# A change to a kernel

A Trainium2 kernel in raw Bass. Each change is traced through the code before it is run; then its result is given, and at the end why.

## The inputs

From the reference program:

~~~python
kernel_name = 'mk_decoder_preln_d2_seqx_r8_8fcdd1'
~~~

The reference program's inputs, by name, type and shape:

~~~text
x: float32 [2, 256, 512]
ctx_4096: float32 [2, 512, 512]
L0_xattn_x1_scale: float32 [1]
L0_xattn_x1_zp: float32 [1]
L0_xattn_x2_scale: float32 [1]
L0_xattn_x2_zp: float32 [1]
L0_ffn_w_gate: float32 [1376, 512]
L0_ffn_w_up: float32 [1376, 512]
L0_ffn_w_down: float32 [512, 1376]
L1_attn_freqs_cos: float32 [1, 64]
L1_attn_freqs_sin: float32 [1, 64]
L1_attn_wq: float32 [4096, 512]
L1_attn_wk: float32 [1024, 512]
L1_attn_wv: float32 [1024, 512]
L1_attn_wo: float32 [512, 4096]
L1_attn_k_cache: float32 [128, 32, 8, 128]
L1_attn_v_cache: float32 [128, 32, 8, 128]
L1_attn_block_idx: int32 [16]
L1_xattn_Wq: float32 [1536, 512]
L1_xattn_Wk: float32 [384, 512]
L1_xattn_Wv: float32 [384, 512]
L1_xattn_Wo: float32 [512, 1536]
L1_ffn_gate_w: float32 [512, 8]
L1_ffn_expert_w: float32 [8, 512, 512]
~~~

## The kernel

This version passes the check below. Parts that the changes do not touch are left out, as marked.

~~~python
from contextlib import ExitStack
import numpy as np
import concourse.bass as bass
from concourse import mybir
F32, BF16, U32, I32 = mybir.dt.float32, mybir.dt.bfloat16, mybir.dt.uint32, mybir.dt.int32
U16 = mybir.dt.uint16
F8, FR = mybir.dt.float8e4, mybir.dt.float32r
ALU, ACT, AX = mybir.AluOpType, mybir.ActivationFunctionType, mybir.AxisListType
P = 128
B, S, D = 2, 256, 512
TOK = B * S
RT = TOK // P
KT = D // P
CTX = 512
TOPK = int(np.log(D))
LAGS = TOPK - 1
HALF = D // 2 + 1
MX = 32
INTER = 1376
IT = -(-INTER // P)
IP = IT * P
ROUND = 1.5 * 2.0 ** 23
EXPONENT = 0x7F800000
EXPONENT16 = 0x7F80
TINY = 2.0 ** -100
# ... lines 26 to 30 left out
KK = KEYS // P
# ... lines 32 to 49 left out
def decoder_kernel(nc, x, ctx, ctx_t, qscale, wgu, wd, dft, idft, nyq, freqs, wq1, wk1, wv1, wo1,
                   kcache, vcache, block_idx, wq2, wk2, wv2, wo2, gate_w, expert_w, out):
    es = ExitStack()
    with es:
# ... lines 54 to 57 left out
        X = sb("X", [P, RT, D])
        h_base = nc.sbuf_base
        H = sb("H", [P, RT, D])
# ... lines 61 to 64 left out
        identf = sb("identf", [P, P])
# ... lines 66 to 69 left out
        stats = sb("stats", [P, RT, 6])
        mean_var = sb("mean_var", [P, RT, 2])
        neg_mean = sb("neg_mean", [P, RT])
        parts2 = sb("parts2", [P, RT, D // 64])
        var_eps = sb("var_eps", [P, RT])
        rstd = sb("rstd", [P, RT])
# ... lines 76 to 79 left out
        dzs = sb("dzs", [P, 2])
        dconst = sb("dconst", [P, 1])
        rowsum = sb("rowsum", [P, RT])
# ... lines 83 to 93 left out
        blkinv = sb("blkinv", [P, IP // MX])
        blkscale = sb("blkscale", [P, IP // MX])
# ... lines 96 to 125 left out
        KNH = parts_at("KNH", base2 + 16384, 2048).rearrange("p (g t) -> p g t", g=KV1)
# ... lines 127 to 134 left out
        G = [at(offset, LAGS * D).rearrange("p (i f) -> p i f", i=LAGS) for offset in (23808, 38144, 0, 11520)]
        DG = [at(34048, 1024), at(21760, 512)]
        KC = at(0, 4096).rearrange("p (b g t) -> p b g t", b=NSEL, g=KV1)
        KN = at(16384, 2048).rearrange("p (g t) -> p g t", g=KV1)
# ... lines 139 to 153 left out
        idle = EV0[:, 0, CTX // P:KK, :].rearrange("p k c -> p (k c)")
# ... lines 155 to 175 left out
        HQ = at(65536, 2048, BF16).rearrange("p (r f) -> p r f", r=RT)
        IQT = at(69632, IP, BF16).rearrange("p (k t) -> p k t", k=IT)
        H8 = at(72448, D, F8)
        HQ_COPY = at(42240, 2048, BF16).rearrange("p (r f) -> p r f", r=RT)
        WGU = at(106688, KT * 2 * IP, BF16).rearrange("p (k c) -> p k c", k=KT)
        WD = at(106688 + KT * 2 * IP * 2, IT * D, BF16).rearrange("p (k o) -> p k o", k=IT)
        WQ = at(86016, 2048).rearrange("p (j k c) -> p j k c", j=GH, k=KT)
        WO = at(94208, 2048).rearrange("p (j o) -> p j o", j=GH)
        QTH = parts_at("QTH", base + 102400, 2048).rearrange("p (j t) -> p j t", j=GH)
# ... lines 185 to 203 left out
        QT = at(133120, 2048).rearrange("p (j t) -> p j t", j=GH)
        KCL = parts_at("KCL", base, 4096).rearrange("p (b g t) -> p b g t", b=NSEL, g=KV1)
        KNL = parts_at("KNL", base + 16384, 2048).rearrange("p (g t) -> p g t", g=KV1)
# ... lines 207 to 209 left out
        QTL = parts_at("QTL", base + 133120, 2048).rearrange("p (j t) -> p j t", j=GH)
        HTL = parts_at("HTL", h_base, 2048).rearrange("p (k t) -> p k t", k=KT)
        OTL = parts_at("OTL", ht_base, 2048).rearrange("p (j t) -> p j t", j=GH)
        PS = es.enter_context(nc.psum_tensor("PS", [P, 8, 512], F32))
        def bank(n):
            return PS[:, n, :]
# ... lines 216 to 224 left out
        names = """x_in qs_in dft_in freqs_in gw_in bidx_in ctxn_in ctxt_in ew_in wx_in0 wx_in1 wx_in2 wx_in3 kc_in vc_in
            wq_rounded cn_scaled cn_clipped
            vn_out0 vn_out1 vr_in v_hi v_ready pt_hi w2_in w2_hi w2_ready
            ek_in spilled kch_ready kcl_ready w_hi w_ready ht_hi ht_lo q_raw q_hi ot_hi exw_hi exw_ready
            wkv_in wo_in exw_in0 exw_in1 h2_out out_done
# ... lines 230 to 236 stand in the diff
            ot_half ot_half_hi ot_half_ev q_moved ot_moved q_psum q_cos q_ready vn_psum vn_ev
            sc_ready nmax_ready exp_done rsum_ready pn_ready pt_psum pt_out1 pt_out0 ot_psum ot_ev
            y_psum y_added
            lg_psum lg_diff lg_exp me_psum me_added""".split()
        s = {n: sem(n) for n in names}
# ... lines 242 to 248 left out
        NCH = IT
        CHUNKS = [2 * D] * NCH + [IP] * (D // P)
        CONTEXT_AT = {0: (0,), 2: (1, 2), 3: (3,), 4: (4,), 5: (5,), 6: (6,), 7: (7,), 13: (8, 9)}
        CONTEXT_LATE = ((10, 11, 12), (13, 14, 15))
        TAPS_AT = {9: 0, 10: 1, 11: 2, 12: 3}
        KPAIRS = KV1 // 2
        def weight_chunk(c):
            return WX[c % 4][:, 0:CHUNKS[c]]
        def chunk_blocks(c):
            return (2, D // MX) if c < NCH else (1, IP // MX)
        def interleaved(ap, c):
            t, _ = chunk_blocks(c)
            return ap.rearrange("p (t e b) -> p t e b", t=t, e=MX)
        def tops(c):
            n, (t, _) = CHUNKS[c], chunk_blocks(c)
            half, quarter = (top_scratch[int(c >= NCH)][:, a:b] for a, b in ((0, n // 2), (n // 2, 3 * n // 4)))
            return [ap.rearrange("p (t e b) -> p t e b", t=t, e=MX >> i + 1) for i, ap in enumerate((half, quarter))]
# ... lines 266 to 268 left out
        def repeated(ap, c):
            t, b = chunk_blocks(c)
            return of_blocks(ap, c).unsqueeze(2).broadcast_to([P, t, MX, b])
# ... lines 272 to 291 left out
        def blocks(ap, n):
            return ap.rearrange("p (b e) -> p b e", e=MX)
        def spread(ap, nb):
            return ap[:, 0:nb].unsqueeze(2).broadcast_to([P, nb, MX])
        block = es.enter_context(nc.Block())
        @block.sync
        def _(sp):
            def load_chunk(c):
                if c >= 4:
                    sp.wait_ge(s["wq_rounded"], c - 3)
                dst = weight_chunk(c)
                if c < NCH:
                    src = wgu[c * 2 * P:(c + 1) * 2 * P, :].rearrange("(t p) f -> p t f", p=P)
                    dst = dst.rearrange("p (t f) -> p t f", t=2)
                else:
                    src = wd[(c - NCH) * P:(c - NCH + 1) * P, :]
                sp.dma_start(dst, src).then_inc(s[f"wx_in{c % 4}"], 16)
            load_chunk(0)
            sp.dma_start(X[:], x.rearrange("(r p) f -> p r f", p=P)).then_inc(s["x_in"], 16)
# ... lines 311 to 322 left out
            sp.wait_ge(s["h_ready"], RT)
# ... lines 324 to 326 left out
            for n in range(1, 4):
                load_chunk(n + 1)
                sp.wait_ge(s["cn_used"], n)
# ... lines 330 to 424 left out
            sp.wait_ge(s["b_psum"], RT)
# ... lines 426 to 438 left out
            sp.wait_ge(s["down_used"], RT)
# ... lines 440 to 459 left out
            for r in range(RT):
                sp.wait_ge(s["me_added"], RT * (NEXP - 1) + r + 1)
                sp.dma_start(out[r * P:(r + 1) * P, :], X[:, r, :]).then_inc(s["out_done"], 16)
            sp.wait_ge(s["out_done"], 16 * RT)
        @block.gpsimd
        def _(pool):
            pool.memset(identf[:], 0.0).then_inc(s["pool_chain"], 1)
# ... lines 467 to 479 left out
            def layer_norm(stage, halves=range(2)):
                if stage < 3:
                    pool.wait_ge(s["ln_var"], stage + 1)
                    pool.tensor_tensor(rstd[:], var_eps[:], minus_half[:], ALU.pow).then_inc(s["ln_rstd"], 1)
                    return
                for half in halves:
                    rows = slice(2 * half, 2 * half + 2)
                    pool.wait_ge(s["ln_var"], norm_steps(stage) + half + 1)
                    pool.tensor_tensor(rstd[:, rows], var_eps[:, rows], minus_half[:, rows], ALU.pow)\
                        .then_inc(s["ln_rstd"], 1)
            layer_norm(0)
            def context_quantised(n):
# ... lines 492 to 495 left out
                pool.tensor_scalar(CQ[:, n // 2, (n % 2) * 2:(n % 2) * 2 + 2, :], CN, qconst[:, 0:1], qconst[:, 1:2],
                                   ALU.mult, ALU.add).then_inc(s["cn_used"], 1)
# ... lines 498 to 502 left out
            pool.wait_ge(s["qs_ready"], 1)
# ... lines 504 to 521 left out
            def attention(first, groups, hd):
                def group(g, gg, first_group=False, last=False):
                    for u in range(UNITS):
                        pool.wait_ge(s["rsum_ready"], UNITS * gg + u + 1)
                        pool.tensor_tensor(PR[:, u % 4, :], PR[:, u % 4, :],
                                           rsum[:, u % 4:u % 4 + 1].broadcast_to([P, KEYS]),
                                           ALU.mult).then_inc(s["pn_ready"], 1)
# ... lines 529 to 561 left out
        def _(act):
            def transposed(i):
                c0 = S if i == 1 else 0
                for k in (0, 2):
                    act.wait_ge(s["ht_psum"], KT * i + k + 1)
                    act.activation(HT[:, k, c0:TOK], bank(k)[:, c0:TOK], ACT.Copy).then_inc(s["ht_act"], 1)
                if i:
                    for k in range(KT):
# ... lines 570 to 572 left out
                        act.activation(fr(HTH[:, k, :]), HT[:, k, :], ACT.Copy).then_inc(s["ht_hi"], 1)
            def squared(stage):
                act.wait_ge(s["ln_mean"], stage + 1)
# ... lines 576 to 578 left out
            def weight_hi(raw, hi, heads=1):
                act.activation(fr(hi), raw, ACT.Copy).then_inc(s["w_hi"], heads)
            def context_step(n):
                act.wait_ge(s["ectx_psum"], n + 1)
                b, m = divmod(n, 8)
                if m < 4:
                    o, i = EK0[:, m, b, 0:CTX], bank(6 + n % 2)[0:HD2, :]
                else:
                    o, i = EV0[:, b, m - 4, :], bank(6 + n % 2)[:, 0:KV2 * HD2]
                act.activation(o, i, ACT.Copy).then_inc(s["ectx_ev"], 1)
            def weight_step(w):
# ... lines 590 to 594 left out
                else:
                    d, part = divmod(w - NCH, 2)
                    k0, k1 = (0, 8) if part == 0 else (8, IT)
                    act.activation(WD[:, k0:k1, d * P:(d + 1) * P],
                                   bankb(4 + w % 2)[:, 0:(k1 - k0) * P].rearrange("p (k c) -> p k c", c=P),
                                   ACT.Copy).then_inc(s["wt_ev"], 1)
            def tap_diagonals(r):
                if r == 0:
                    act.wait_ge(s["tapw_ready"], 1)
                    act.wait_ge(s["ident"], 1)
                    act.wait_ge(s["cn_used"], 4)
# ... lines 606 to 619 left out
            def context_clipped(n):
                act.wait_ge(s["cn_scaled"], n + 1)
                act.activation(CN, CN, ACT.Identity, bias=qconst[:, 2:3]).then_inc(s["act_chain"], 1)
                act.wait_ge(s["act_chain"], 2 * n + 1)
                act.activation(CN, CN, ACT.Relu, bias=qconst[:, 3:4], scale=-1.0).then_inc(s["act_chain"], 1)
                act.wait_ge(s["act_chain"], 2 * n + 2)
                act.activation(CN, CN, ACT.Relu, bias=qconst[:, 4:5], scale=-1.0).then_inc(s["cn_clipped"], 1)
# ... lines 627 to 635 left out
            for c in range(len(CHUNKS)):
# ... lines 637 to 640 left out
                for n in CONTEXT_AT.get(c, ()):
                    context_step(n)
# ... lines 643 to 651 left out
            act.wait_ge(s["dzs_ready"], 1)
            for b in range(B):
                act.wait_ge(s["csum_psum"], b + 1)
                act.activation(CSD[:, b, :], bank(4 + b), ACT.Copy, scale=dzs[:, 0:1]).then_inc(s["csum_used"], 1)
            for n in CONTEXT_LATE[0]:
                context_step(n)
            def quantised_out(r, bk, psum, ready):
                act.wait_ge(s[psum], r + 1)
# ... lines 660 to 671 stand in the diff
                if r >= 2:
                    act.wait_ge(s["sg_free"], r - 1)
                act.activation(SG[r % 2], PS[:, 0:3, :].rearrange("p a n -> p (a n)")[:, 0:IP], ACT.Silu)\
                   .then_inc(s["tanh_ready"], 1)
            def inner_transposed(r, part):
                k0, k1 = ((0, 8), (8, IT))[part]
                act.wait_ge(s["iqt_psum"], 2 * r + part + 1)
                act.activation(IQT[:, k0:k1, :],
                               bankb(6)[:, 0:(k1 - k0) * P].rearrange("p (k c) -> p k c", c=P),
                               ACT.Copy).then_inc(s["iqt_ready"], 1)
# ... lines 682 to 684 left out
            for r in range(1, RT):
                if r == RT - 1:
                    gate_tanh(1)
                quantised_out(r, 6 + r % 2, "hqt_psum", "hqt_ready")
            def new_values_out1(n):
                act.wait_ge(s["vn_psum"], n + 1)
                if n >= 2:
# ... lines 692 to 702 stand in the diff
                if r + 2 < RT:
                    gate_tanh(r + 2)
                elif r == RT - 1:
                    new_values_out1(2)
                inner_transposed(r, 1)
                if r == 0:
                    act.wait_ge(s["spilled"], 32)
                    act.wait_ge(s["kc_in"], 16 * NSEL)
                for b in ((0,), (4,), (8, 12), ())[r]:
# ... lines 712 to 717 stand in the diff
            def rope_cos(n, table):
                act.wait_ge(s["q_psum"], n + 1)
                act.wait_ge(s["q_raw"], n)
                act.activation(QTMP, bank(B_MISC), ACT.Copy, scale=table[:, 0:1]).then_inc(s["q_cos"], 1)
            def attention(first, groups, rotated, hd, new_values_out, prepare):
                tiles = PK if first else GH
                q_out, q_hi, v_out = (Q_OUT2, Q_HI2, V_OUT2) if first else (Q_OUT, Q_HI, V_OUT)
                def queries_out(G, j):
# ... lines 726 to 728 left out
                    else:
# ... lines 730 to 732 left out
                        act.activation(QT[:, j, :], bank(B_MISC), ACT.Copy,
                                       scale=float(hd) ** -0.5).then_inc(s["q_raw"], heads_done(first, j))
                def queries_hi(G, j):
                    act.wait_ge(s["q_raw"], KPAIRS + GH * G + j + 1)
                    act.activation(fr(QTH[:, j, :]), QT[:, j, :], ACT.Copy).then_inc(s["q_hi"], heads_done(first, j))
                def head_out(G, j):
                    act.wait_ge(s["ot_psum"], GH * G + j + 1)
                    act.activation(fr(OTH[0:hd, j, :]), bank(B_OT)[0:hd, :], ACT.Copy).then_inc(s["ot_hi"], 1)
                def exps(U, slot, pair):
                    act.wait_ge(s["nmax_ready"], U + 1)
                    act.activation(PR[:, slot, :], SC[pair][:, 0:KEYS], ACT.Exp, bias=nmax[:, slot:slot + 1],
                                   accum_out=psum_exp[:, slot:slot + 1]).then_inc(s["exp_done"], 1)
                def group(g, tail, last):
                    for u in range(UNITS):
# ... lines 747 to 754 left out
                        for half in range(2):
                            act.wait_ge(s["pt_psum"], 2 * U + half + 1)
                            act.activation(fr(PTH[:, (u // 4) % 2, 3 * half:3 * half + 3, u % 4 * P:(u % 4 + 1) * P]),
                                           bank(B_PT[half])[:, 0:3 * P].rearrange("p (k c) -> p k c", k=3),
                                           ACT.Copy).then_inc(s["pt_hi"], 1)
# ... lines 760 to 771 left out
                        if not first and u == (2 if tail else 4):
                            act.wait_ge(s["vr_in"], 16 * (g + 1))
                            act.activation(fr(VSH), VS1, ACT.Copy).then_inc(s["v_hi"], 1)
                        if first and u == (3 if tail else 4):
                            for i, (a, b) in enumerate(V2_PIECES):
                                act.wait_ge(s["vr_in"], 16 * KV1 + 48 * (g - KV1) + 16 * 3)
                                act.activation(fr(VH2[:, a:b, :]), VR2[i], ACT.Copy).then_inc(s["v_hi"], 1)
# ... lines 779 to 805 left out
            for n in range(KPAIRS + GH):
# ... lines 807 to 809 left out
                act.activation(QTMP, bank(4 + n % 4), ACT.Copy,
                               scale=(rope_k if n < KPAIRS else rope_q)[:, 0:1]).then_inc(s["q_cos"], 1)
            def second_weights_hi():
# ... lines 813 to 816 left out
                act.activation(fr(WK2H), WK2, ACT.Copy).then_inc(s["w2_hi"], 1)
# ... lines 818 to 820 left out
            for h in range(KV2):
                act.activation(fr(EKH[:, h, :, 0:CTX]), EK[:, h, :, 0:CTX], ACT.Copy).then_inc(s["kch_ready"], 1)
            act.activation(fr(WV2H), WV2, ACT.Copy).then_inc(s["w2_hi"], 1)
            transposed(2)
            for n in range(KV2):
                act.wait_ge(s["vn_psum"], 4 + n + 1)
                act.activation(EK[:, n, :, CTX:KEYS], bank(n)[0:HD2, :].rearrange("p (b t) -> p b t", b=B),
                               ACT.Copy).then_inc(s["vn_ev"], 1)
# ... lines 829 to 836 left out
            def first_experts_hi():
                for e in range(2):
                    act.wait_ge(s[f"exw_in{e}"], 16)
                    act.activation(fr(EXWH[:, e]), EXW[:, e], ACT.Copy).then_inc(s["exw_hi"], 1)
# ... lines 841 to 844 left out
            def expert_hi(i, e):
                act.wait_ge(s[f"exw_in{e}"], 16 * (i + 1))
                act.activation(fr(EXWH[:, e]), EXW[:, e], ACT.Copy).then_inc(s["exw_hi"], 1)
# ... lines 848 to 851 left out
        def _(dve):
            chain = [0]
            def step(ins):
                chain[0] += 1
                ins.then_inc(s["dve_chain"], 1)
                dve.wait_ge(s["dve_chain"], chain[0])
            def layer_norm(stage, first=None, second=None):
                if stage < 3:
                    def summed(out):
                        step(dve.tensor_reduce(parts2[:], parts.rearrange("p r (b e) -> p r b e", e=8),
                                               AX.X, ALU.add))
                        step(dve.tensor_reduce(out, parts2[:], AX.X, ALU.add))
                    for r in range(RT):
                        ins = dve.tensor_reduce(parts[:, r, :], X[:, r, :].rearrange("p (b e) -> p b e", e=8),
                                                AX.X, ALU.add)
                    step(ins)
                    summed(mean_var[:, :, 0])
                    dve.tensor_scalar(neg_mean[:], mean_var[:, :, 0], -1.0 / D, None, ALU.mult)\
                       .then_inc(s["ln_mean"], 1)
                    step(dve.tensor_scalar(mean_var[:, :, 0], mean_var[:, :, 0], 1.0 / D, None, ALU.mult))
                    if first:
                        first()
                    for r in range(RT):
                        dve.wait_ge(s["ln_squared"], RT * stage + r + 1)
                        ins = dve.tensor_reduce(parts[:, r, :], H[:, r, :].rearrange("p (b e) -> p b e", e=8),
                                                AX.X, ALU.add)
                    step(ins)
                    summed(var_eps[:])
                    dve.tensor_scalar(var_eps[:], var_eps[:], 1.0 / D, 1e-5, ALU.mult, ALU.add)\
                       .then_inc(s["ln_var"], 1)
# ... lines 882 to 888 stand in the diff
                        dve.wait_ge(s["ln_rstd"], norm_steps(stage) + r // 2 + 1)
                    dve.tensor_scalar(H[:, r, :], X[:, r, :], mean_var[:, r, 0:1], rstd[:, r:r + 1],
                                      ALU.subtract, ALU.mult).then_inc(s["h_ready"], 1)
            def row_stats(stage, r):
                dve.bn_stats(stats[:, r, :], X[:, r, :]).then_inc(s["ln_stats"], 1)
                if r % 2:
                    dve.wait_ge(s["ln_stats"], RT * (stage - 3) + r + 1)
                    for i in (r - 1, r):
                        ins = dve.bn_aggr(mean_var[:, i, :], stats[:, i, :])
                    step(ins)
                    dve.tensor_scalar(var_eps[:, r - 1:r + 1], mean_var[:, r - 1:r + 1, 1], 1e-5, None, ALU.add)\
                       .then_inc(s["ln_var"], 1)
# ... lines 901 to 910 left out
            def block_scale(src, nb, down):
                step(dve.tensor_reduce(blkamax[:, 0:nb], src, AX.X, ALU.max, apply_absolute_value=True))
                a = blkamax[:, 0:nb].bitcast(U32)
                step(dve.tensor_scalar(a, a, EXPONENT, None, ALU.bitwise_and))
                step(dve.tensor_scalar(blkscale[:, 0:nb], blkamax[:, 0:nb], TINY, down, ALU.max, ALU.mult))
                step(dve.reciprocal(blkinv[:, 0:nb], blkscale[:, 0:nb]))
            def weight_exponents(c):
                dve.wait_ge(s[f"wx_in{c % 4}"], 16 * (c // 4 + 1))
                halves = weight_chunk(c).bitcast(U16).rearrange("p (n h) -> p n h", h=2)
                dve.tensor_scalar(weight_magic(c).bitcast(U16), halves[:, :, 1], EXPONENT16, None, ALU.bitwise_and)\
                   .then_inc(s["wexp_ready"], 1)
            def weight_shifted(c):
                w = weight_chunk(c)
                dve.wait_ge(s["magic_ready"], c + 1)
                dve.scalar_tensor_tensor(w, weight_magic(c), ROUND / 2, w, ALU.mult, ALU.subtract)\
                   .then_inc(s["wx_shifted"], 1)
            def weight_top(c):
# ... lines 928 to 930 left out
                dve.tensor_reduce(of_blocks(block_top[c % 2], c), tops(c)[1].rearrange("p t e b -> p t b e"),
                                  AX.X, ALU.max).then_inc(s["amax_ready"], 1)
            def weight_halves(c, i):
                src = tops(c)[0] if i else interleaved(weight_magic(c), c)
                n = MX >> i + 1
# ... lines 936 to 941 left out
            def weight_rounded(c):
# ... lines 943 to 945 left out
                dve.scalar_tensor_tensor(WQ8[:, c % 2, 0:CHUNKS[c]], weight_magic(c), ROUND / 2, weight_chunk(c),
                                         ALU.mult, ALU.subtract).then_inc(s["wq_rounded"], 1)
            def weight_least(c):
                dve.wait_ge(s["amax_ready"], c + 1)
                dve.tensor_scalar(of_blocks(block_step[c % 2], c), of_blocks(block_top[c % 2], c), 0.25, None, ALU.mult)\
# ... lines 951 to 964 left out
            def weight_step(c, begun=False):
# ... lines 966 to 978 left out
                    weight_top(c + 1)
                weight_capped(c, 1)
                if ahead:
                    weight_least(c + 1)
# ... lines 983 to 996 stand in the diff
                else:
                    q8 = q8.rearrange("p (e b) -> p e b", e=MX)
# ... lines 999 to 1005 stand in the diff
            weight_top(0)
            weight_least(0)
            weight_grid(0)
            dve.wait_ge(s["x_in"], 16)
            layer_norm(0, lambda: weight_shifted(0), lambda: weight_rounded(0))
            dve.wait_ge(s["qs_in"], 16)
            dve.reciprocal(inv_s[:], qs[:].rearrange("p (i c) -> p c i", c=2)[:, 0, :]).then_inc(s["qs_ready"], 1)
            transposed(0)
            def quantised_constants():
                step(dve.tensor_tensor(s12[:], qs[:, 0:1], qs[:, 2:3], ALU.mult))
                step(dve.tensor_scalar(dz[:], qs[:].rearrange("p (i c) -> p c i", c=2)[:, 1, :], -1.0, 128.0,
                                       ALU.mult, ALU.add))
                step(dve.tensor_scalar(dzs[:], dz[:], s12[:, 0:1], None, ALU.mult))
                dve.tensor_scalar(dconst[:], dzs[:, 0:1], dz[:, 1:2], float(D), ALU.mult, ALU.mult)\
                   .then_inc(s["dzs_ready"], 1)
                dve.wait_ge(s["dzs_ready"], 1)
            def rope_constants():
# ... lines 1023 to 1025 left out
                step(dve.tensor_scalar(rope_k[64:128, 1:2], cs[64:128, 1:2], -1.0, None, ALU.mult))
                step(dve.tensor_scalar(rope_q[:], rope_k[:], float(HD1) ** -0.5, None, ALU.mult))
# ... lines 1028 to 1033 left out
            for i in range(2):
                dve.tensor_tensor(SQ[:, i, :], SQ[:, i, :], SQ[:, i + 2, :], ALU.add).then_inc(s["power_ready"], 1)
# ... lines 1036 to 1047 left out
            step(dve.tensor_scalar(rowbase[:], rowbase[:], 2.0 * D, None, ALU.mult))
            dve.tensor_tensor(tapoff[:], top_at[:, :, 0:LAGS],
                              rowbase[:].unsqueeze(2).broadcast_to([P, RT, LAGS]), ALU.add)\
               .then_inc(s["off_ready"], 1)
            step(dve.tensor_reduce(tapm[:], tapv[:], AX.X, ALU.max))
            dve.tensor_tensor(tapv[:], tapv[:], tapm[:].unsqueeze(2).broadcast_to([P, RT, TOPK]), ALU.subtract)\
# ... lines 1054 to 1056 left out
            step(dve.tensor_reduce(tapm[:], tapw[:], AX.X, ALU.add))
            step(dve.reciprocal(tapm[:], tapm[:]))
            dve.tensor_tensor(tapw[:], tapw[:], tapm[:].unsqueeze(2).broadcast_to([P, RT, TOPK]), ALU.mult)\
# ... lines 1060 to 1062 left out
            for r in range(RT):
                dve.wait_ge(s["tap_psum"], r + 1)
                dve.tensor_tensor(X[:, r, :], X[:, r, :], bank(r), ALU.add).then_inc(s["tap_added"], 1)
            dve.wait_ge(s["tap_added"], RT)
            layer_norm(1, quantised_constants, rope_constants)
            dve.wait_ge(s["h_ready"], 2 * RT)
            for r in range(RT):
                h = H[:, r, :]
                step(dve.tensor_scalar(h, h, inv_s[:, 0:1], qs[:, 1:2], ALU.mult, ALU.add))
# ... lines 1072 to 1081 stand in the diff
                dve.scalar_tensor_tensor(X[:, r, :], H[:, r, :], rowsum[:, r:r + 1], X[:, r, :],
# ... lines 1083 to 1095 stand in the diff
                dve.wait_ge(s["tanh_ready"], r + 1)
                dve.wait_ge(s["up_psum"], r + 1)
                sg = SG[r % 2]
                dve.tensor_tensor(sg, sg, PS[:, 3:6, :].rearrange("p a n -> p (a n)")[:, 0:IP], ALU.mult)\
                   .then_inc(s["up_used"], 1)
                dve.wait_ge(s["up_used"], r + 1)
                if r == RT - 1:
                    normalised(3, (0, 1))
# ... lines 1104 to 1115 stand in the diff
                dve.scalar_tensor_tensor(dst[0:64, :], bank(bk)[64:128, :], table[64:128, 1:2], QTMP[0:64, :],
                                         ALU.mult, ALU.add)
                dve.scalar_tensor_tensor(dst[64:128, :], bank(bk)[0:64, :], table[0:64, 1:2], QTMP[64:128, :],
                                         ALU.mult, ALU.add).then_inc(s["q_raw"], 1)
            def split_rows(n, lo, raw, hi, heads=1):
# ... lines 1121 to 1124 left out
            def attention(first, groups, rotated, hd, last_queries, prepare):
                tiles = PK if first else GH
                q_out, q_split, v_out = (Q_OUT2, Q_SPLIT2, V_OUT2) if first else (Q_OUT, Q_SPLIT, V_OUT)
                def row_max(U, slot, pair):
                    dve.wait_ge(s["sc_ready"], U + 1)
                    dve.tensor_reduce(nmax[:, slot:slot + 1], SC[pair][:, 0:KEYS], AX.X, ALU.max, negate=True)\
                       .then_inc(s["nmax_ready"], 1)
                def row_sum(U, slot):
                    dve.wait_ge(s["exp_done"], U + 1)
                    dve.reciprocal(rsum[:, slot:slot + 1], psum_exp[:, slot:slot + 1]).then_inc(s["rsum_ready"], 1)
# ... lines 1135 to 1146 left out
                def output_added(G, r, bk):
                    dve.wait_ge(s["y_psum"], RT * G + r + 1)
                    dve.tensor_tensor(X[:, r, :], X[:, r, :], bank(bk), ALU.add).then_inc(s["y_added"], 1)
# ... lines 1150 to 1207 left out
            def first_rows(n):
                if n < KPAIRS:
                    dst, hi, lo = (k[:, 2 * n:2 * n + 2, :].rearrange("p g t -> p (g t)") for k in (KN, KNH, KNL))
                else:
                    dst, hi, lo = (q[:, n - KPAIRS, :] for q in (QT, QTH, QTL))
# ... lines 1213 to 1247 left out
            for r in range(RT):
                ins = dve.max(top8[:, r, :], logit[:, r, :])
            step(ins)
            for r in range(RT):
                ins = dve.max_index(top_at[:, r, :], top8[:, r, :], logit[:, r, :])
# ... lines 1253 to 1259 left out
            for r in range(RT):
                dve.tensor_scalar(wexp[:, r, :], iota8[:], gate_at[:, r, 0:1], gate_p[:, 0, r:r + 1],
                                  ALU.is_equal, ALU.mult)
                ins = dve.tensor_scalar(wexp2[:, r, :], iota8[:], gate_at[:, r, 1:2], gate_p[:, 1, r:r + 1],
# ... lines 1264 to 1266 left out
            def two_experts(i, last):
                for e in range(2):
                    for r in range(RT):
                        dve.wait_ge(s["me_psum"], RT * (2 * i + e) + r + 1)
                        dve.scalar_tensor_tensor(X[:, r, :], bank(4 * e + r), wexp[:, r, bass.ds(2 * i + e, 1)],
                                                 X[:, r, :], ALU.mult, ALU.add).then_inc(s["me_added"], 1)
# ... lines 1273 to 1280 left out
        def _(pe):
            def transposed(i, rows=range(RT)):
                for r in rows:
                    pe.wait_ge(s["h_ready"], RT * (i and i + 2) + r + 1)
# ... lines 1285 to 1293 left out
            def context_step(n):
                b, m = divmod(n, 8)
                pe.wait_ge(s["ctxt_in"], 16 * (b + 1))
                if n >= 2:
                    pe.wait_ge(s["ectx_ev"], n - 1)
                for k in range(KT):
                    if m < 4:
                        mm = pe.matmul(bank(6 + n % 2)[0:HD2, :], EWK[:, k, m * HD2:(m + 1) * HD2], CTXT[:, k, :],
                                       start=k == 0, stop=k == KT - 1)
                    else:
                        mm = pe.matmul(bank(6 + n % 2)[:, 0:KV2 * HD2], CTXT[:, k, (m - 4) * P:(m - 3) * P],
                                       EWV[:, k, :], start=k == 0, stop=k == KT - 1)
                mm.then_inc(s["ectx_psum"], 1)
# ... lines 1307 to 1330 left out
            for n in CONTEXT_AT[0]:
                context_step(n)
            weight_step(1)
            pe.wait_ge(s["power_ready"], 2)
            for r in range(RT):
                o, rows = bank(r)[:, 0:HALF], slice(r * P, (r + 1) * P)
# ... lines 1337 to 1339 left out
            def taps(r):
                pe.wait_ge(s["dg_ready"], TOPK * (r + 1))
                pe.wait_ge(tap_in[r], 16 * LAGS)
                for k in range(TOPK):
                    src = H[:, r, :] if k == LAGS else G[r][:, k, :]
                    mm = pe.matmul(bank(r), tap_diagonal(r, k), src, start=k == 0, stop=k == LAGS)
                mm.then_inc(s["tap_psum"], 1)
            for c in range(2, len(CHUNKS)):
# ... lines 1348 to 1350 left out
                for n in CONTEXT_AT.get(c, ()):
                    context_step(n)
            pe.wait_ge(s["cn_used"], 4)
            pe.wait_ge(s["wt_ev"], steps[0])
            for b in range(B):
                for k in range(KT):
                    mm = pe.matmul(bank(4 + b), onesb[:], CQ[:, b, k, :], start=k == 0, stop=k == KT - 1)
                mm.then_inc(s["csum_psum"], 1)
            def quantised_transposed(r, bk):
                for k in range(KT):
                    mm = pe.transpose(bankb(bk)[:, k * P:(k + 1) * P], HQ[:, r, k * P:(k + 1) * P], identb[:])
                return mm
            for n in CONTEXT_LATE[0]:
# ... lines 1364 to 1372 stand in the diff
                                   start=k == 0, stop=k == KT - 1)
                mm.then_inc(s["b_psum"], 1)
            pe.wait_ge(s["b_used"], RT)
            for n in CONTEXT_LATE[1]:
                context_step(n)
            pe.wait_ge(s["ectx_ev"], 16)
            def ffn_input(r):
                pe.wait_ge(s["hq_ready"], r + 1)
# ... lines 1381 to 1400 left out
            def inner_transposed(r, part):
                if part == 0:
                    pe.wait_ge(s["iq_ready"], r + 1)
                if r or part:
                    pe.wait_ge(s["iqt_ready"], 2 * r + part)
                k0, k1 = ((0, 8), (8, IT))[part]
                for n in range(k0, k1):
# ... lines 1408 to 1418 stand in the diff
            for r in range(1, RT):
                if r == RT - 1:
                    gate(1)
                ffn_input(r)
# ... lines 1423 to 1429 left out
                                   WV1[k // 2][:, k % 2, (n % 2) * 512:(n % 2 + 1) * 512], start=k == 0, stop=k == KT - 1)
                mm.then_inc(s["vn_psum"], 1)
            def new_keys1(n):
                if n < 2:
                    pe.wait_ge(s["vn_ev"], n + 3)
                if n == 3:
                    pe.wait_ge(s["down_used"], RT)
                for i in range(2):
                    for k in range(KT):
                        mm = pe.matmul(bank(4 + n)[:, i * S:(i + 1) * S],
                                       WK1[:, k, (2 * n + i) * HD1:(2 * n + i + 1) * HD1], HT[:, k, 0:S],
                                       start=k == 0, stop=k == KT - 1)
                mm.then_inc(s["q_psum"], 1)
            for r in range(RT):
# ... lines 1444 to 1475 left out
            def attention(first, groups, hd, keys, new_values):
                def scores(g, U, u, pair):
                    j, r = divmod(u, RT)
                    rows = slice(r * P, (r + 1) * P)
# ... lines 1480 to 1700 left out
def tables():
# ... lines 1702 to 1708 left out
    inv = np.cos(2 * np.pi * np.outer(f, lag) / D) * np.where(f == 0, 1, 2)[:, None] / D
    nyq = (np.cos(np.pi * lag) - 1)[None, :] / D
    fwd = fwd.reshape(KT, P, KT, P).transpose(1, 0, 2, 3)
    inv = inv.reshape(2, P, HALF).transpose(1, 0, 2)
    return fwd.astype(np.float32), inv.astype(np.float32), nyq.astype(np.float32)
def kernel(**inputs):
# ... lines 1715 to 1738 left out
    fwd, inv, nyq = tables()
# ... lines 1740 to 1775 left out
~~~

## The check

Each version is built for the chip and then run in the instruction-level simulator with its race detector on. The run must end, and the outputs must be finite and agree with the reference within bounds. A version can fail by a data race, a semaphore race, a deadlock, NaN or inf, wrong values, a read of memory that it has not written, or a refusal by the build. The simulator fills memory that was never written with NaN and refuses most reads of bytes that still belong to an earlier tile. The race detector takes semaphore waits and drains, with what follows from them, as order. Queue order serves between TensorE's matmuls and transposes, except in the row-tile case below; on another engine it does not order a compute instruction's write after an earlier compute instruction's read, whatever the distance. It also counts as data races, when nothing orders them, two engines on one PSUM bank and 32-partition quadrant, reads included; two matmuls from different row tiles of one tiling mode into one bank and quadrant; and two Pool instructions in which different Q7 cores both read or both write the same 16 partitions, the cores being counted from each operand's start partition. A wait on an engine's compute instruction covers its earlier compute instructions. Most reads of SBUF or PSUM bytes last written under another tensor's name are refused, padding included.

## Change 1, to the kernel above

~~~diff
--- before.py
+++ after.py
@@ -230,7 +230,7 @@
             consts ident rowbase_done iota_done pool_chain act_chain dve_chain
             ln_stats ln_mean ln_squared ln_var ln_rstd h_ready ht_psum ht_act ht_dve
             dft_psum sq_ready power_ready corr_psum tap_diff tap_exp off_ready tapw_ready dg_ready tap_psum tap_added
-            qs_ready dzs_ready row_summed cn_used csum_psum csum_used q1_ready at_psum at_ready b_psum b_used
+            qs_ready dzs_ready row_summed row_const h_act cn_used csum_psum csum_used q1_ready at_psum at_ready b_psum b_used
             wexp_ready wx_shifted tops_ready amax_ready step_ready magic_ready caps_ready wq_capped wq8_ready wt_psum wt_ev ectx_psum ectx_ev
             ht0_psum ht0_ready hq_ready hqt_psum hqt_ready gate_psum up_psum tanh_ready up_used sg_free iq_ready iqt_psum iqt_ready
             down_psum down_used
@@ -660,12 +660,18 @@
                 act.activation(HQT[:, :, r * P:(r + 1) * P], bankb(bk)[:, 0:D].rearrange("p (k c) -> p k c", k=KT),
                                ACT.Copy).then_inc(s[ready], 1)
             for r in range(RT):
-                act.wait_ge(s["q1_ready"], r + 1)
+                quantised_out(r, r, "at_psum", "at_ready")
                 act.activation(HQ_COPY[:, r, :], HQ[:, r, :], ACT.Copy, accum_out=rowsum[:, r:r + 1]).then_inc(s["row_summed"], 1)
-                quantised_out(r, r, "at_psum", "at_ready")
             squared(2)
-            for n in CONTEXT_LATE[1]:
+            for n in CONTEXT_LATE[1][:-1]:
                 context_step(n)
+            act.wait_ge(s["ln_rstd"], 3)
+            for r in (2, 3):
+                act.activation(H[:, r, :], X[:, r, :], ACT.Identity, bias=neg_mean[:, r:r + 1]).then_inc(s["h_act"], 1)
+            for r in (2, 3):
+                act.wait_ge(s["h_act"], r - 1)
+                act.activation(H[:, r, :], H[:, r, :], ACT.Copy, scale=rstd[:, r:r + 1]).then_inc(s["h_act"], 1)
+            context_step(CONTEXT_LATE[1][-1])
             quantised_out(0, 6, "hqt_psum", "hqt_ready")
             def gate_tanh(r):
                 act.wait_ge(s["gate_psum"], r + 1)
@@ -692,11 +698,15 @@
                     act.wait_ge(s[f"vn_out{n % 2}"], 16)
                 act.activation(VNEW[:, n % 2, :], bank(4 + n % 2), ACT.Copy)\
                    .then_inc(s["vn_ev"], 1)
+            def down_out(r):
+                act.wait_ge(s["down_psum"], r + 1)
+                act.activation(X[:, r, :], bank(7), ACT.Copy).then_inc(s["down_used"], 1)
             for r in range(RT):
                 if r == RT - 1:
                     for k in range(KT):
                         act.wait_ge(s["ht0_psum"], k + 1)
                         act.activation(HT[:, k, 0:S], bank(k)[:, 0:S], ACT.Copy).then_inc(s["ht0_ready"], 1)
+                    down_out(RT - 2)
                     new_values_out1(0)
                     new_values_out1(1)
                 inner_transposed(r, 0)
@@ -712,6 +722,8 @@
                     act.activation(fr(KCH[:, b:b + 4]), KC[:, b:b + 4], ACT.Copy).then_inc(s["kch_ready"], 1)
                 act.wait_ge(wq_in[r], 16)
                 weight_hi(WQ[:, r], WQH[:, r])
+                if r != RT - 2:
+                    down_out(r)
             new_values_out1(3)
             act.wait_ge(s["consts"], 2)
             act.activation(gate_e[:], minus_half[:], ACT.Exp).then_inc(s["act_chain"], 1)
@@ -882,7 +894,7 @@
                     if second:
                         second()
                     dve.wait_ge(s["ln_rstd"], stage + 1)
-                normalised(stage, range(RT))
+                normalised(stage, range(2 if stage == 2 else RT))
             def normalised(stage, rows):
                 for r in rows:
                     if stage >= 3 and r % 2 == 0:
@@ -983,14 +995,16 @@
                     weight_grid(c + 1)
             def act_quant(dst, src, n, q8, natural, transposed_parts=0):
                 nb = n // MX
+                block_scale(blocks(src, n) if natural else src.rearrange("p (e b) -> p b e", e=MX), nb, 16.0)
+                return quantised_row(dst, src, n, q8, natural, blkscale[:, 0:nb], blkinv[:, 0:nb], transposed_parts)
+            def quantised_row(dst, src, n, q8, natural, scale, inv, transposed_parts=0):
+                nb = n // MX
                 if natural:
-                    block_scale(blocks(src, n), nb, 16.0)
-                    step(dve.tensor_tensor(blocks(src, n), blocks(src, n), spread(blkinv, nb), ALU.mult))
+                    step(dve.tensor_tensor(blocks(src, n), blocks(src, n),
+                                           inv.unsqueeze(2).broadcast_to([P, nb, MX]), ALU.mult))
                 else:
-                    block_scale(src.rearrange("p (e b) -> p b e", e=MX), nb, 16.0)
                     src_eb = src.rearrange("p (e b) -> p e b", e=MX)
-                    step(dve.tensor_tensor(src_eb, src_eb, blkinv[:, 0:nb].unsqueeze(1).broadcast_to([P, MX, nb]),
-                                           ALU.mult))
+                    step(dve.tensor_tensor(src_eb, src_eb, inv.unsqueeze(1).broadcast_to([P, MX, nb]), ALU.mult))
                 step(dve.tensor_scalar(q8, src, 7.5 / 64, -7.5 / 64, ALU.min, ALU.max, saturate=False))
                 if natural:
                     q8 = blocks(q8, n).rearrange("p b e -> p e b")
@@ -999,7 +1013,7 @@
                     if transposed_parts:
                         dve.wait_ge(s["iqt_psum"], transposed_parts)
                 return dve.tensor_tensor(dst.rearrange("p (e b) -> p e b", e=MX), q8,
-                                         blkscale[:, 0:nb].unsqueeze(1).broadcast_to([P, MX, nb]), ALU.mult)
+                                         scale.unsqueeze(1).broadcast_to([P, MX, nb]), ALU.mult)
             weight_exponents(0)
             weight_halves(0, 0)
             weight_halves(0, 1)
@@ -1072,10 +1086,12 @@
                 step(dve.tensor_scalar(h, h, 0.0, 255.0, ALU.max, ALU.min))
                 dve.tensor_scalar(HQ[:, r, :], h, ROUND, -(ROUND + 128.0), ALU.add, ALU.add)\
                    .then_inc(s["q1_ready"], 1)
-            dve.wait_ge(s["row_summed"], RT)
             dve.wait_ge(s["csum_used"], B)
-            step(dve.tensor_scalar(rowsum[:], rowsum[:], dzs[:, 1:2], dconst[:, 0:1], ALU.mult, ALU.add))
             for r in range(RT):
+                dve.wait_ge(s["row_summed"], r + 1)
+                dve.tensor_scalar(rowsum[:, r:r + 1], rowsum[:, r:r + 1], dzs[:, 1:2], dconst[:, 0:1],
+                                  ALU.mult, ALU.add).then_inc(s["row_const"], 1)
+                dve.wait_ge(s["row_const"], r + 1)
                 dve.wait_ge(s["b_psum"], r + 1)
                 step(dve.scalar_tensor_tensor(H[:, r, :], bank(4 + r), s12[:, 0:1], CSD[:, r // 2, :],
                                               ALU.mult, ALU.add))
@@ -1083,13 +1099,27 @@
                                          ALU.add, ALU.add).then_inc(s["b_used"], 1)
             dve.wait_ge(s["b_used"], RT)
             layer_norm(2)
-            dve.wait_ge(s["h_ready"], 3 * RT)
-            for r in range(RT):
-                act_quant(HQ[:, r, :], H[:, r, :], D, H8, True).then_inc(s["hq_ready"], 1)
+            dve.wait_ge(s["h_ready"], 2 * RT + 2)
+            act_quant(HQ[:, 0, :], H[:, 0, :], D, H8, True).then_inc(s["hq_ready"], 1)
+            dve.wait_ge(s["hq_ready"], 1)
+            nb = D // MX
+            amax3, scale3, inv3 = (idle[:, 3 * nb * i:3 * nb * (i + 1)] for i in range(3))
+            for r in range(1, RT):
+                if r >= 2:
+                    dve.wait_ge(s["h_act"], r + 1)
+                ins = dve.tensor_reduce(amax3[:, nb * (r - 1):nb * r], blocks(H[:, r, :], D), AX.X, ALU.max,
+                                        apply_absolute_value=True)
+            dve.sem_inc(s["h_ready"], 2)
+            step(ins)
+            step(dve.tensor_scalar(amax3.bitcast(U32), amax3.bitcast(U32), EXPONENT, None, ALU.bitwise_and))
+            step(dve.tensor_scalar(scale3, amax3, TINY, 16.0, ALU.max, ALU.mult))
+            step(dve.reciprocal(inv3, scale3))
+            for r in range(1, RT):
+                of_row = slice(nb * (r - 1), nb * r)
+                quantised_row(HQ[:, r, :], H[:, r, :], D, H8, True, scale3[:, of_row], inv3[:, of_row])\
+                    .then_inc(s["hq_ready"], 1)
                 dve.wait_ge(s["hq_ready"], r + 1)
-            def down_added(r):
-                dve.wait_ge(s["down_psum"], r + 1)
-                dve.tensor_tensor(X[:, r, :], X[:, r, :], bank(7), ALU.add).then_inc(s["down_used"], 1)
+            def down_stats(r):
                 dve.wait_ge(s["down_used"], r + 1)
                 row_stats(3, r)
             for r in range(RT):
@@ -1104,12 +1134,12 @@
                 act_quant(IQ, sg, IP, I8, False, 2 * r).then_inc(s["iq_ready"], 1)
                 dve.sem_inc(s["sg_free"], 1)
                 if r:
-                    down_added(r - 1)
+                    down_stats(r - 1)
             for b in range(0, NSEL, 4):
                 dve.wait_ge(s["kch_ready"], b // 4 + 1)
                 dve.tensor_tensor(fr(KCL[:, b:b + 4]), KC[:, b:b + 4], KCH[:, b:b + 4], ALU.subtract)\
                     .then_inc(s["kcl_ready"], 1)
-            down_added(RT - 1)
+            down_stats(RT - 1)
             dve.wait_ge(s["down_used"], RT)
             def rotate(n, bk, dst, table):
                 dve.wait_ge(s["q_cos"], n + 1)
@@ -1364,9 +1394,13 @@
                 context_step(n)
             pe.wait_ge(s["csum_used"], B)
             pe.wait_ge(s["ectx_ev"], 16 - len(CONTEXT_LATE[1]))
-            for r in range(RT):
+            def cross_rows(r):
                 pe.wait_ge(s["q1_ready"], r + 1)
                 quantised_transposed(r, r).then_inc(s["at_psum"], 1)
+            cross_rows(0)
+            for r in range(RT):
+                if r + 1 < RT:
+                    cross_rows(r + 1)
                 pe.wait_ge(s["at_ready"], r + 1)
                 for k in range(KT):
                     mm = pe.matmul(bank(4 + r), HQT[:, k, r * P:(r + 1) * P], CQ[:, r // 2, k, :],
@@ -1408,11 +1442,12 @@
                     mm = pe.transpose(bankb(6)[:, (n - k0) * P:(n - k0 + 1) * P], IQ[:, n * P:(n + 1) * P], identb[:])
                 mm.then_inc(s["iqt_psum"], 1)
             def down(r):
-                pe.wait_ge(s["iqt_ready"], 2 * r + 2)
                 if r:
                     pe.wait_ge(s["down_used"], r)
+                pe.matmul(bank(7), identf[:], X[:, r, :], start=True, stop=False)
+                pe.wait_ge(s["iqt_ready"], 2 * r + 2)
                 for k in range(IT):
-                    mm = pe.matmul(bank(7), IQT[:, k, :], WD[:, k, :], start=k == 0, stop=k == IT - 1)
+                    mm = pe.matmul(bank(7), IQT[:, k, :], WD[:, k, :], start=False, stop=k == IT - 1)
                 mm.then_inc(s["down_psum"], 1)
             gate(0)
             up(0)
~~~

### Trace

1. Hunks in order.
- The names list gains `row_const` and `h_act`.
- ACT's cross rows: the `q1_ready` wait goes, and `quantised_out` moves ahead of the `HQ_COPY` sum. Banks 0-3, `HQT`, `rowsum`.
- ACT splits `CONTEXT_LATE[1]` and normalises H rows 2 and 3.
- ACT gains `down_out`: bank 7 to X, `down_used`.
- `normalised` at stage 2 covers only rows 0 and 1.
- `act_quant` is split, and `quantised_row` takes scale and inverse operands.
- DVE updates `rowsum` per row.
- DVE quantises row 0 alone and takes the block scales of rows 1-3 together in `idle`.
- DVE's `down_added` becomes `down_stats`.
- PE pipelines `cross_rows`.
- PE's `down` seeds bank 7 with `identf` times X.

2. Does ACT still have an order on HQ without `q1_ready`? PE runs `pe.wait_ge(s["q1_ready"], r + 1)` before the transpose that raises `at_psum`, and `quantised_out` waits for `at_psum >= r+1`. The order reaches ACT's HQ read through PE. The later overwrite of HQ by DVE comes after `row_summed` and `b_psum`, so both earlier readers are finished.

3. PE pipeline. `cross_rows(0)` (bank 0) is issued before the loop; trip 0 issues `cross_rows(1)` (bank 1), then waits for `at_ready` 1 and writes bank 4. Trip 1 writes bank 2 by transpose and bank 5 by matmul. Trip 3 has no next row and writes bank 7. ACT reads bank r while PE writes bank r+1, or a bank of 4-7, so no bank is shared. Banks 6 and 7 are free of context steps by `ectx_ev >= 13`, and banks 4 and 5 by `csum_used`. For `HQT`, row r's columns are written before `at_ready` r+1.

4. Per-row `rowsum`. `row_summed >= r+1` precedes the DVE update, `row_const >= r+1` precedes its use as a scalar, and `dconst` and `dzs` were waited for under `dzs_ready`. Does DVE overwrite H[:, r] while its own quantising read may be open? `row_summed` r+1 follows `at_psum`, hence `q1_ready` r+1, hence that read. There is no cycle: ACT's row r needs only PE's transpose r, whose `q1_ready` comes from an earlier DVE loop.

5. ACT normalisation. `ln_rstd >= 3` is met by Pool's third whole-tile pow, since each stage below 3 gives one increment. That follows `ln_var` 3, which DVE raises after all its reductions of H, so ACT may overwrite the squares. `neg_mean` was covered by `ln_mean` in `squared(2)`. `h_act` counts: rows 2 and 3 give 1 and 2; the second loop waits for 1, then 2, and gives 3 and 4. DVE waits for 3 at r=2 and 4 at r=3. Each value is produced by ACT alone. The value is (X - mean)·rstd with the same two roundings, as ScalarE computes scale and bias in fp32. X came from DVE before `ln_mean`.

6. Could this block deadlock? PE's context step 15 waits for `ectx_ev >= 14`, given by ACT's step 13, which stands before the new block. ACT's wait for `ln_rstd` needs `ln_squared` 12, already issued by `squared(2)`. DVE then needs only `h_act`. PE waits for `ectx_ev` 16, which comes from ACT's last context step directly afterwards. The chain ends.

7. `h_ready` count. Stages 0 and 1 give 8, the two rows give 10, and `dve.wait_ge(..., 2 * RT + 2)` is 10. `dve.sem_inc(s["h_ready"], 2)` brings 12. The stage 3 wait in `transposed(1)` is 4·3+r+1 = 13 upward, so the total agrees. The increment follows the wait for 10 and precedes stage 3's increments on the same queue, with `step` waits between. It does not act as a completion signal for the reductions, but `step(ins)` does.

8. Joint scales. D/MX = 16, so each of `amax3`, `scale3` and `inv3` has 48 columns, 144 altogether. Row 1 writes 0:16, row 2 16:32, row 3 32:48; `of_row` selects the same parts. A [P,16] slice unsqueezed to [P,16,32] is legal, as it was with `spread`. Each dependent instruction goes through `step`. H8 from row 0 is finished by `hq_ready` 1, and each later row ends with its own wait. Does the context write these bytes? ACT writes `EV0[:, b, m - 4, :]` with indices 0-3, while `idle` starts at CTX//P = 4. Its size, dtype and other users are on left-out lines; the printed lines show no clash.

9. Is the stage 3 `rstd` write by Pool ordered after ACT's reads of columns 2 and 3? Those reads end at `h_act` 4, seen by DVE long before it raises stage 3's `ln_var`. Pool waits for `ln_var`, which closes the hazard.

10. Seeded down projection. `identf` is [128,128] fp32 and X[:, r, :] is [128,512] fp32, so identity-transposed times X is X. Bank 7 holds 512 fp32. The first matmul has `start=True` and the IT = 11 others `start=False`; the bits stay set, so X plus the projection accumulates. The seed goes through PE, which is one of the two ways that the Trainium skill's PSUM page gives for a nonzero seed. ACT then copies, rather than adds, the sum into X. X was completed at `b_used`, which PE waited for.

11. The seed now comes ahead of `iqt_ready` 2r+2. Is bank 7 free at r=0? Its last earlier reader is ACT's `quantised_out(3, 7, ...)`. PE's `inner_transposed(0, 1)` waits for `iqt_ready >= 1`, raised by an ACT instruction after that copy, and a wait covers earlier instructions. The call order on lines 1444-1475 is left out; with `down(0)` after that transpose this closes. For r=1..3, `down_used >= r` precedes the seed and is raised by ACT's read of bank 7. `new_keys1(3)` waits for `down_used` 4.

12. Waits around `down_out`. At r=0 ACT has issued both `iqt_ready` increments and `gate_tanh(2)` before it waits for `down_psum` 1. At r=1 `gate_tanh(3)` needs `sg_free` 2, raised by DVE before `down_stats(0)` is needed beyond `down_used` 1, which ACT gave at r=0. At r=3 ACT takes `ht0_psum` first: this needs `normalised(3, (0, 1))`, hence `down_used` 2 only, which ACT gave at r=1. DVE's `down_stats(2)` comes after. Then `down_out(2)` needs `iqt_ready` 6, given at r=2. `down_out(3)` follows `inner_transposed(3, 1)`.

13. What can still tie a knot: ACT now waits for `wq_in[3]` before raising `down_used` 4, while SP has a `down_used >= RT` wait. If the load of WQ row 3 stood behind that wait, there would be a cycle. The SP lines are left out. WQ covers 86016 to 94208 bytes and lies clear of WGU and WD, so no printed need places it there. PE's placement of `new_values` relative to `down(2)` is likewise unseen.

14. X accesses. ACT's write of X[:, r] follows `down_psum` r+1, which covers PE's read of it; DVE's `row_stats` follows `down_used`. ACT's own stage 2 reads of rows 2 and 3 are ordered through `h_act`, DVE and PE.

15. Weighing: no printed line gives a race, wrong value or refusal. The riskiest new access is the seed matmul into bank 7 ahead of `iqt_ready`; it is closed by `pe.wait_ge(s["iqt_ready"], 2 * r + part)` in `inner_transposed` and by `down_used`. The remaining risk is a cycle through left-out SP or PE lines, or another user of `idle`. The forecast is a pass.

Verdict before the run: it passes the check (chance of passing: 77 in 100).

### Result

The version passed the check. It also gave the right result on a Trainium2 chip.

## Why change 1 passed

A near version failed with a data race:

~~~text
PsumBankConflict: PSUM bank conflict (core 0): Activation READ(PS) and the earlier DVE READ(PS) both use PSUM bank 7, partitions 0-31, and nothing orders them: the earlier instruction is DVE instruction #321 and engine Activation is only synchronized with DVE instructions through #313.
Prior Instruction I-3525 : DVE BNStats wait:S[down_psum]>=1 out=[dt.float32@stats_set:[[24, 128], [1, 6]]] in=[dt.float32@PS_set+3584:[[4096, 128], [1, 512]]]  update:S[ln_stats]++1
Current Instruction I-1528 : ACT Activation wait:S[down_psum]>=1 out=[dt.float32@X_set:[[2048, 128], [1, 512]]] in=[dt.float32@PS_set+3584:[[4096, 128], [1, 512]], 0, 1, 0] func=ActivationFunctionType.Copy  update:S[down_used]++1
~~~

From that version to this one:

~~~diff
--- before.py
+++ after.py
@@ -902,6 +902,6 @@
                     dve.tensor_scalar(H[:, r, :], X[:, r, :], mean_var[:, r, 0:1], rstd[:, r:r + 1],
                                       ALU.subtract, ALU.mult).then_inc(s["h_ready"], 1)
-            def row_stats(stage, r, src=None):
-                dve.bn_stats(stats[:, r, :], X[:, r, :] if src is None else src).then_inc(s["ln_stats"], 1)
+            def row_stats(stage, r):
+                dve.bn_stats(stats[:, r, :], X[:, r, :]).then_inc(s["ln_stats"], 1)
                 if r % 2:
                     dve.wait_ge(s["ln_stats"], RT * (stage - 3) + r + 1)
@@ -1121,6 +1121,6 @@
                 dve.wait_ge(s["hq_ready"], r + 1)
             def down_stats(r):
-                dve.wait_ge(s["down_psum"], r + 1)
-                row_stats(3, r, bank(7))
+                dve.wait_ge(s["down_used"], r + 1)
+                row_stats(3, r)
             for r in range(RT):
                 dve.wait_ge(s["tanh_ready"], r + 1)
@@ -1131,5 +1131,4 @@
                 dve.wait_ge(s["up_used"], r + 1)
                 if r == RT - 1:
-                    dve.wait_ge(s["down_used"], 2)
                     normalised(3, (0, 1))
                 act_quant(IQ, sg, IP, I8, False, 2 * r).then_inc(s["iq_ready"], 1)
@@ -1446,5 +1445,4 @@
                 if r:
                     pe.wait_ge(s["down_used"], r)
-                    pe.wait_ge(s["ln_stats"], r)
                 pe.matmul(bank(7), identf[:], X[:, r, :], start=True, stop=False)
                 pe.wait_ge(s["iqt_ready"], 2 * r + 2)
@@ -1472,5 +1470,4 @@
                 if n == 3:
                     pe.wait_ge(s["down_used"], RT)
-                    pe.wait_ge(s["ln_stats"], RT)
                 for i in range(2):
                     for k in range(KT):
~~~

The easiest place to break was bank 7 after the seeded projection. `down(r)` ends in one `down_psum` increment, and the bank must be copied to X and its row statistics taken. In this version only ACT reads the bank: `down_out` waits for `down_psum`, copies bank 7 into X and raises `down_used`. DVE's `down_stats` has `dve.wait_ge(s["down_used"], r + 1)` and then `row_stats(3, r)`, which reads `X[:, r, :]` in SBUF. PE's next seed waits for `down_used >= r`.

The near version called `row_stats(3, r, bank(7))` behind `down_psum`, the same wait that releases ACT. The message names both sides: DVE BNStats I-3525 and Activation I-1528, each with `S[down_psum]>=1`, both reading bank 7, with ACT synchronized to DVE only through #313. A shared wait releases two readers but orders neither.

The deciding rule is that two engines may not use one PSUM bank and quadrant unordered, reads included. It comes from the message and the stated check. The Trainium skill's PSUM page agrees and reports ScalarE-read with VectorE-read collisions on trn2. The near version on a chip: not run.

The trace in hindsight. The forecast was right. Step 14 closed the near version's hazard with "DVE's `row_stats` follows `down_used`", while step 10 noted that ACT copies the sum; step 15 named the seed matmul instead as the riskiest access. Recounted values hold: `h_ready` 10 and 12, then 13 upward; 48 columns each and 144 in all; 11 projection matmuls; `ectx_ev` 13, 14 and 16. Steps 8, 11, 12 and 13 leaned on left-out lines: other users of `idle`, PE's call order, and SP's place for the fourth WQ load. The clean check settles those for race and deadlock in the simulator, and the chip run gave the right result.

To carry over. When a PSUM evacuation moves to another engine, list every engine that still reads the bank: two readers released by the same matmul semaphore are unordered, so let the second wait for the copy and read its SBUF result.
